# A change to a kernel

A Trainium2 kernel in Tile. Each change is traced through the code before it is run; then its result is given, and at the end why.

## The inputs

From the reference program:

~~~python
kernel_name = 'mk_gps_d1_gnn_r8_200d90'
~~~

The reference program's inputs, by name, type and shape:

~~~text
x: float32 [1250, 1024]
src: int32 [20000]
dst: int32 [20000]
edge_type_8: int32 [20000]
L0_gnn_weight: float32 [8, 1024, 1024]
L0_gnn_root: float32 [1024, 1024]
L0_gnn_bias: float32 [1024]
L0_gnn_w_gate: float32 [2048, 1024]
L0_gnn_b_gate: float32 [1024]
L0_mix_gamma: float32 [1024]
L0_mix_w_q: float32 [1024, 128]
L0_mix_w_kv: float32 [1024, 256]
L0_mix_w_out: float32 [128, 1024]
L0_ffn_w_gate: float32 [352, 1024]
L0_ffn_w_up: float32 [352, 1024]
L0_ffn_w_down: float32 [1024, 352]
~~~

## The kernel

This version passes the check below. Parts that the changes do not touch are left out, as marked.

~~~python
from contextlib import ExitStack
import concourse.bass as bass
import concourse.tile as tile
from concourse import mybir
from concourse._compat import with_exitstack
from concourse.masks import make_identity
F32 = mybir.dt.float32
F32R = mybir.dt.float32r
BF = mybir.dt.bfloat16
I32 = mybir.dt.int32
AF = mybir.ActivationFunctionType
ALU = mybir.AluOpType
AX = mybir.AxisListType
PSUM = bass.MemoryType.PSUM
DRAM = bass.MemoryType.DRAM
N, D, R, E, I = 1250, 1024, 8, 20000, 352
NB, BR = 10, 128
KC = D // 128
ET, EP = 160, 125
NHI = 10
ST = 157
ZERO = 128 * ST
MORE = 4096
H, DH = 8, 16
FIRST = 3
LAG = 2
EARLY = 140
FW = 5
SUMS = 5
PLAIN = 3
TOP = -4096
LOW = 2.0 ** -12
EXPONENT = 0x7F800000
STEP = 1.5 * 2.0 ** 22
BELOW = 1.0 - 2.0 ** -24
def block_rows(b):
    return slice(b * BR, min((b + 1) * BR, N))
def rows_of(b):
    return min(BR, N - b * BR)
@with_exitstack
def gps_layer(ctx: ExitStack, tc: tile.TileContext, x, src, dst, et, w_rel, w_root, bias,
              w_gate, b_gate, gamma, w_q, w_kv, w_out, f_gate, f_up, f_down, out):
    nc = tc.nc
    V, S, G, T = nc.vector, nc.scalar, nc.gpsimd, nc.tensor
    dram = ctx.enter_context(tc.tile_pool(name="dram", bufs=1, space=DRAM))
    const = ctx.enter_context(tc.tile_pool(name="const", bufs=1))
    psum = {}
    def psum_pools(stack, side="left", **bufs):
        for name, n in bufs.items():
            psum[name] = stack.enter_context(tc.tile_pool(name=f"ps_{name}", bufs=n, space=PSUM, side=side))
    HD = D // 2
    y_d = [dram.tile([R * N, HD], F32, name=f"y{i}_d") for i in range(2)]
    root_d = dram.tile([N, D], F32, name="root_d")
    gx_d = dram.tile([N, D], F32, name="gx_d")
    qkv_d = dram.tile([N, 384], F32, name="qkv_d")
    fgu_d = dram.tile([2 * I, D], F32, name="fgu_d")
    fdn_d = dram.tile([D, I], F32, name="fdn_d")
    seg_d = [dram.tile([ZERO + 1 + ST, HD], F32, name=f"seg{i}_d") for i in range(2)]
    lo_d = dram.tile([1, E], BF, name="lo_d")
    sort_d = dram.tile([128 * ST, 4], F32, name="sort_d")
    banks = [0]
    def mm_tile():
        banks[0] += 1
        return psum["more" if "more" in psum and banks[0] % 3 == 0 else "mm"].tile([128, 512], F32, name="mm")
    def tr_tile():
        return psum["tr"].tile([128, 4, 128], F32, name="tr")
    def sm_tile():
        return psum["sg" if "sg" in psum else "sm"].tile([128, 512], F32, name="sm")
    turn, turns = [0], [1]
    def evac(o, i):
        turn[0] ^= turns[0]
        if turn[0]:
            S.copy(o, i)
        else:
            V.tensor_copy(o, i)
    ident = const.tile([128, 128], F32, name="ident")
    make_identity(nc, ident)
    iota_n = const.tile([128, ST], F32, name="iota_n")
    G.iota(iota_n, pattern=[[1, ST]], base=0, channel_multiplier=0,
           allow_small_or_imprecise_dtypes=True)
    pidx = const.tile([128, 1], F32, name="pidx")
    G.iota(pidx, pattern=[[0, 1]], base=0, channel_multiplier=1,
           allow_small_or_imprecise_dtypes=True)
    shift = const.tile([BR, NB], F32, name="shift")
    eps = const.tile([128, 1], F32, name="eps")
    V.memset(eps, 1e-5)
    hdiff = const.tile([128, H], F32, name="hdiff")
    G.iota(hdiff, pattern=[[-DH, H]], base=0, channel_multiplier=1,
           allow_small_or_imprecise_dtypes=True)
    mask8 = const.tile([128, H], F32, name="mask8")
    V.tensor_scalar(mask8, hdiff, 0.0, None, op0=ALU.is_ge)
    V.scalar_tensor_tensor(mask8, hdiff, float(DH - 1), mask8, op0=ALU.is_le, op1=ALU.mult)
    rstd = const.tile([BR, NB], F32, name="rstd")
    rms = const.tile([BR, NB, 2], F32, name="rms")
# ... lines 95 to 97 left out
    node_at = const.tile([128, NHI], I32, name="node_at")
    def mean_rstd(pool, o, xt):
        n = xt.shape[0]
        bs = pool.tile([BR, 2, 6], F32, name="bs", bufs=2)[:n]
        for c in range(2):
            V.bn_stats(bs[:, c, :], xt[:, c * 512:(c + 1) * 512])
        V.bn_aggr(o, bs)
        S.activation(o[:, 1:2], o[:, 1:2], AF.Sqrt, bias=eps[:n])
        V.reciprocal(o[:, 1:2], o[:, 1:2])
    def normalize(o, xt, mr):
        V.tensor_scalar(o, xt, mr[:, 0:1], mr[:, 1:2], op0=ALU.subtract, op1=ALU.mult)
    def quantize(pool, o, xt, p, n, bufs=2, wide=D):
        nb = n // 16
        v3 = lambda t: t.rearrange("p (b c) -> p b c", c=16)
        sc = pool.tile([128, 2, D // 16], F32, name="q_sc", bufs=bufs)
        V.tensor_reduce(sc[:p, 0, :nb], v3(xt), AX.X, ALU.max, apply_absolute_value=True)
# ... lines 114 to 116 left out
        a_t = pool.tile([128, wide], F32, name="q_a", bufs=bufs)
        a = a_t[:p, :n]
        V.tensor_tensor(v3(a), v3(xt), sc[:p, 1, :nb][:, :, None].to_broadcast([p, nb, 16]), ALU.mult)
        m_t = pool.tile([128, wide], F32, name="q_m", bufs=bufs)
        m = m_t[:p, :n]
        V.tensor_scalar(m.bitcast(I32), a.bitcast(I32), EXPONENT, None, op0=ALU.bitwise_and)
        V.tensor_scalar(m, m, 1.0, STEP, op0=ALU.max, op1=ALU.mult)
# ... lines 124 to 126 left out
    def transpose_cols(o, xt, p, chunks, col):
        for g in range(0, len(chunks), 4):
            ps = tr_tile()
            part = chunks[g:g + 4]
            for j, (c0, c) in enumerate(part):
                T.transpose(ps[:c, j, :p], xt[:p, c0:c0 + c], ident[:p, :p])
            full = [j for j, (_, c) in enumerate(part) if c == 128]
            if full:
                evac(o[:, g:g + len(full), col:col + p], ps[:, :len(full), :p])
            for j, (_, c) in enumerate(part):
                if c != 128:
                    evac(o[:c, g + j, col:col + p], ps[:c, j, :p])
    D_CHUNKS = [(k * 128, 128) for k in range(KC)]
    I_CHUNKS = [(0, 128), (128, 128), (256, 96)]
    mid = ExitStack()
    ep = mid.enter_context(tc.tile_pool(name="ep", bufs=1, side="right"))
    late_r = ExitStack()
    yp = late_r.enter_context(tc.tile_pool(name="yp", bufs=2, side="right"))
    rawp = late_r.enter_context(tc.tile_pool(name="rawp", bufs=3, side="right"))
    topp = late_r.enter_context(tc.tile_pool(name="topp", bufs=2, side="right"))
    scattered = ExitStack()
    pp = scattered.enter_context(tc.tile_pool(name="pp", bufs=1, side="right"))
    limbs = ExitStack()
    with ExitStack() as front:
        psum_pools(front, mm=4, tr=2, sm=2)
        xp = front.enter_context(tc.tile_pool(name="xp", bufs=1, side="right"))
        wk = front.enter_context(tc.tile_pool(name="wk", bufs=11, side="right"))
        xnT = xp.tile([128, KC, N], F32, name="xnT")
        turn[0], turns[0] = 1, 0
        first_w = []
        with tc.tile_pool(name="ln", bufs=2) as ln:
            mv = ln.tile([BR, NB, 2], F32, name="mv", bufs=1)
            V.memset(mv, 1.0)
            for b in range(NB):
                n = rows_of(b)
                xt = ln.tile([BR, D], F32, name="xt", bufs=8)[:n]
                nc.sync.dma_start(xt, x[block_rows(b), :])
                if b == 1:
                    for k in range(KC):
                        first_w.append(wk.tile([128, HD], F32, name="wt"))
                        nc.sync.dma_start(first_w[k], w_rel[0, k * 128:(k + 1) * 128, :HD])
                bs = ln.tile([BR, 2, 6], F32, name="bs")[:n]
                for c in range(2):
# ... lines 170 to 178 left out
            V.tensor_tensor(rms[:, :, 0], rms[:, :, 0], rstd, ALU.mult)
            V.tensor_scalar(rms[:, :, 0], rms[:, :, 0], float(D), None, op0=ALU.mult)
            V.tensor_scalar(rms[:, :, 0], rms[:, :, 0], 1e-24, None, op0=ALU.max)
            S.activation(rms[:, :, 0], rms[:, :, 0], AF.Sqrt)
            V.reciprocal(rms[:, :, 0], rms[:, :, 0])
            V.tensor_scalar(rms[:, :, 0], rms[:, :, 0], float(D) ** 0.5, None, op0=ALU.mult)
            V.tensor_scalar(rms[:, :, 1], rms[:, :, 0], float(DH) ** -0.5, None, op0=ALU.mult)
        turns[0] = 1
        with (tc.tile_pool(name="so", bufs=1, side="right") as so,
              tc.tile_pool(name="sc", bufs=2, side="right") as sc):
            raw = {}
            for name, a in (("dst", dst), ("src", src), ("et", et)):
                raw[name] = so.tile([80, 2, EP], I32, name=f"raw_{name}")
                G.dma_start(raw[name], a.rearrange("(a b c) -> b a c", a=2, b=80))
            lo_i = so.tile([80, 2, EP], I32, name="lo_i")
            hi_i = so.tile([80, 2, EP], I32, name="hi_i")
            V.tensor_scalar(lo_i, raw["dst"], 127, None, op0=ALU.bitwise_and)
            V.tensor_scalar(hi_i, raw["dst"], 7, None, op0=ALU.logical_shift_right)
            lo_b = so.tile([80, 2, EP], BF, name="lo_b")
            V.tensor_copy(lo_b, lo_i)
            G.dma_start(lo_d.rearrange("o (a b c) -> b (o a) c", a=2, b=80), lo_b)
            fl = so.tile([80, 5, 2, EP], F32, name="fl")
            V.tensor_copy(fl[:, 0], lo_i)
            V.tensor_copy(fl[:, 1], hi_i)
            V.scalar_tensor_tensor(fl[:, 2], hi_i, float(R), raw["et"], op0=ALU.mult, op1=ALU.add)
            V.scalar_tensor_tensor(fl[:, 3], raw["et"], float(N), raw["src"], op0=ALU.mult, op1=ALU.add)
            V.tensor_copy(fl[:, 4], raw["dst"])
            lo = so.tile([EP, ET], F32, name="lo")
            hi = so.tile([EP, ET], F32, name="hi")
            hr = so.tile([EP, ET], F32, name="hr")
            dcol = so.tile([EP, ET], F32, name="dcol")
            pay = pp.tile([EP, ET, 4], F32, name="pay")
# ... lines 211 to 215 left out
            def onehot(o, n, val, t0, nt):
                V.tensor_tensor(o, iota_n[:EP, None, :n].to_broadcast([EP, nt, n]),
                                val[:, t0:t0 + nt][:, :, None].to_broadcast([EP, nt, n]), ALU.is_equal)
            CT = 10
            hist = so.tile([128, ET // CT, CT, NHI], F32, name="hist")
            cnt_ps = sm_tile()
            for c in range(ET // CT):
                t0 = c * CT
                olo = sc.tile([EP, CT, 128], BF, name="olo")
                ohi = sc.tile([EP, CT, NHI], BF, name="ohi")
                ohr = sc.tile([EP, CT, NHI * R], BF, name="ohr")
# ... lines 227 to 229 left out
                hp = psum["sm"].tile([128, CT, NHI], F32, name="sm")
# ... lines 231 to 237 left out
            grp = so.tile([128, ET // CT + 1, NHI], F32, name="grp")
# ... lines 239 to 242 left out
            tri = so.tile([128, 128], F32, name="tri")
# ... lines 244 to 246 left out
            first = so.tile([128, NHI + 1], F32, name="first")
# ... lines 248 to 250 left out
            def halves_of(v, shape, name):
                whole = so.tile(shape, I32, name=f"{name}_i")
                V.tensor_copy(whole, v)
                V.tensor_scalar(whole, whole, 127, None, op0=ALU.bitwise_and)
                lo_b = so.tile(shape, BF, name=f"{name}_lo")
                V.tensor_copy(lo_b, whole)
                hi_b = so.tile(shape, BF, name=f"{name}_hi")
                V.tensor_tensor(hi_b, v, lo_b, ALU.subtract)
                return hi_b, lo_b
            node_f = so.tile([128, 2, NHI], F32, name="node_f")
            V.tensor_scalar(node_f[:, 0], first[:, 1:], -1.0, float(ZERO + 1), op0=ALU.mult, op1=ALU.add)
            V.scalar_tensor_tensor(node_f[:, 1], deg, 0.0, node_f[:, 0], op0=ALU.is_equal, op1=ALU.mult)
            V.scalar_tensor_tensor(node_f[:, 1], first[:, 1:], -1.0, node_f[:, 1], op0=ALU.add, op1=ALU.add)
            V.tensor_copy(node_at, node_f[:, 1])
            tab = so.tile([128, NHI + NHI * R], F32, name="tab")
# ... lines 266 to 270 left out
            base = so.tile([128, ET // CT, CT, NHI], F32, name="base")
# ... lines 272 to 275 left out
            low = so.tile([128, 128], F32, name="low")
            V.tensor_scalar(low, iota_n[:, :128], pidx, None, op0=ALU.is_lt)
            got = so.tile([EP, 3, ET], F32, name="got")
            rank = so.tile([EP, ET], F32, name="rank")
            LT = 5
            for c in range(ET // LT):
                t0 = c * LT
                db = sc.tile([EP, LT * EP], I32, name="db")
                G.dma_start(db, bass.AP(tensor=dst.tensor, offset=dst.offset + t0 * EP,
                                       ap=[[0, EP], [1, LT * EP]]))
                lb = sc.tile([128, LT * EP], BF, name="lb")
                G.dma_start(lb, lo_d[:, t0 * EP:(t0 + LT) * EP].to_broadcast([128, LT * EP]))
                lT = sc.tile([128, LT * EP], BF, name="lT")
                V.tensor_scalar(lT, lb, pidx, None, op0=ALU.is_equal)
                msk = sc.tile([EP, LT, 2 * NHI + NHI * R], F32, name="msk")
# ... lines 291 to 293 left out
                ps = psum["sm"].tile([128, LT, 2 * NHI + NHI * R], F32, name="sm")
                for j in range(LT):
                    lt = lT[:, j * EP:(j + 1) * EP]
                    r0 = (t0 + j) * NHI
                    for i in range(2):
                        T.matmul(ps[:EP, j, :NHI], lt, base2[i][:, r0:r0 + NHI], start=(i == 0), stop=(i == 1))
                    for i in range(2):
                        T.matmul(ps[:EP, j, NHI:], lt, tab2[i], start=(i == 0), stop=(i == 1))
# ... lines 302 to 304 left out
                for j in range(LT):
                    eq = sc.tile([EP, EP], F32, name="eq")
# ... lines 307 to 312 left out
            pos = so.tile([EP, 2, ET], I32, name="pos")
            V.tensor_copy(pos[:, 0], rank)
            V.tensor_copy(pos[:, 1], got[:, 1])
            prow = so.tile([EP, 2, ET], I32, name="prow")
            ptile = so.tile([EP, 2, ET], I32, name="ptile")
            V.tensor_scalar(prow, pos, 127, None, op0=ALU.bitwise_and)
            V.tensor_scalar(ptile, pos, 7, None, op0=ALU.logical_shift_right)
            row = pp.tile([EP, ET], I32, name="row")
            V.scalar_tensor_tensor(row, prow[:, 0], float(ST), ptile[:, 0], op0=ALU.mult, op1=ALU.add)
            flag = so.tile([EP, ET], F32, name="flag")
            V.tensor_tensor(flag, ptile[:, 0], ptile[:, 1], ALU.is_equal)
            V.scalar_tensor_tensor(pay[:, :, 2], prow[:, 1], -127.0, flag, op0=ALU.add, op1=ALU.mult)
            V.tensor_scalar(pay[:, :, 2], pay[:, :, 2], 127.0, None, op0=ALU.add)
            V.tensor_tensor(flag, rank, got[:, 1], ALU.is_lt)
            V.scalar_tensor_tensor(pay[:, :, 3], flag, float(MORE), dcol, op0=ALU.mult, op1=ALU.add)
            pad = pp.tile([128, 4], F32, name="pad")
            V.memset(pad, 0.0)
            V.memset(pad[:, 3:4], float(2 * MORE))
            sv = sort_d.rearrange("(p t) c -> p t c", t=ST)
            last = E - 128 * (ST - 1)
            nc.sync.dma_start(sv[last:, ST - 1, :], pad[last:, :])
            for t in range(ET):
                st = G.indirect_dma_start(
# ... lines 336 to 339 left out
        def plain(r):
            held = first_w if r == 0 else []
            def piece(b):
                if b == 0 and r:
                    for k in range(KC):
                        held.append(wk.tile([128, HD], F32, name="wt"))
                        nc.sync.dma_start(held[k], w_rel[r, k * 128:(k + 1) * 128, :HD])
                n = rows_of(b)
                ps = mm_tile()
                for k in range(KC):
                    T.matmul(ps[:n], xnT[:, k, block_rows(b)], held[k], start=(k == 0), stop=(k == KC - 1))
                yt = yp.tile([BR, HD], F32, name="yt")[:n]
                S.copy(yt, ps[:n])
                S.dma_start(y_d[0][r * N + b * BR:r * N + b * BR + n, :], yt)
            return [lambda b=b: piece(b) for b in range(NB)]
        for r in range(PLAIN - 1):
            for p in plain(r):
                p()
        xl = limbs.enter_context(tc.tile_pool(name="xl", bufs=1))
        xH = xl.tile([128, KC, N], F32R, name="xH")
        xL = xl.tile([128, KC, N], F32R, name="xL")
        xD = xl.tile([128, KC, N], F32R, name="xD")
        xs = front.enter_context(tc.tile_pool(name="xs", bufs=3, side="right"))
        def x_limbs(k):
            for c0 in range(0, N, 512):
                c = min(512, N - c0)
                cs = slice(c0, c0 + c)
                h = xs.tile([128, 512], F32, name="h")
                lo = xs.tile([128, 512], F32, name="lo", tag="h")
                V.tensor_scalar(h[:, :c].bitcast(I32), xnT[:, k, cs].bitcast(I32), TOP, None, op0=ALU.bitwise_and)
                S.copy(xH[:, k, cs], h[:, :c])
                V.tensor_tensor(lo[:, :c], xnT[:, k, cs], h[:, :c], ALU.subtract)
                S.mul(xL[:, k, cs], lo[:, :c], 1.0 / LOW)
                V.scalar_tensor_tensor(xD[:, k, cs], lo[:, :c], -1.0 / LOW, h[:, :c], op0=ALU.mult, op1=ALU.add)
# ... lines 374 to 377 left out
    key = ep.tile([128, ST], I32, name="key")
    last_row = ep.tile([128, ST], F32, name="last_row")
    weight = ep.tile([128, ST], F32, name="weight")
    def sorted_edges(et_):
        sp = et_.tile([128, ST, 4], F32, name="sp")
        G.dma_start(sp, sort_d.rearrange("(p t) c -> p t c", t=ST))
        with tc.issue_after(anchor[0]):
            V.tensor_copy(key, sp[:, :, 0])
            V.tensor_copy(weight, sp[:, :, 1])
            V.tensor_copy(last_row, sp[:, :, 2])
    gathered_last = [None]
    def gather(nh, t):
        msg = em.tile([128, HD], F32, name="msg")
        gathered_last[0] = G.indirect_dma_start(
            out=msg[:, :], out_offset=None, in_=y_d[nh][:, :],
            in_offset=bass.IndirectOffsetOnAxis(ap=key[:, t:t + 1], axis=0)).ins
        return lambda: segments(nh, t, msg)
    def segments(nh, t, msg):
        sel = eo.tile([128, 128], F32R, name="sel")
        V.tensor_scalar(sel, iota_n[:, :128], last_row[:, t:t + 1], None, op0=ALU.is_equal)
        hi = eo.tile([128, HD], F32R, name="hi")
# ... lines 399 to 401 left out
        seg = eo.tile([128, HD], F32, name="seg", bufs=3)
        ps = sm_tile()
        T.matmul(ps, sel, hi, start=True, stop=False)
        T.matmul(ps, sel, lo, start=False, stop=True)
# ... lines 406 to 409 left out
    def ffn_rows(fq, w, dest, r0, n, c0, c):
        wt = fq.tile([128, HD], F32, name="fw")
        nc.sync.dma_start(wt[:n, :c], w[r0:r0 + n, c0:c0 + c])
        quantize(fq, wt[:n, :c], wt[:n, :c], n, c, bufs=1, wide=HD)
        nc.sync.dma_start(dest[r0:r0 + n, c0:c0 + c], wt[:n, :c])
    gm = ep.tile([128, KC], F32, name="gm")
    with nc.allow_non_contiguous_dma(reason="1024 scales, by partition"):
        nc.sync.dma_start(gm, gamma.rearrange("(k p) -> p k", p=128))
    def limb(job, k):
        raw = rawp.tile([128, HD], F32, name="raw")
        if job is QKV:
            V.memset(raw[:, 384:], 0.0)
            nc.sync.dma_start(raw[:, :128], w_q[k * 128:(k + 1) * 128, :])
            nc.sync.dma_start(raw[:, 128:384], w_kv[k * 128:(k + 1) * 128, :])
            V.tensor_scalar(raw[:, :384], raw[:, :384], gm[:, k:k + 1], None, op0=ALU.mult)
        else:
            nc.sync.dma_start(raw, job[0][k * 128:(k + 1) * 128, :])
        h = topp.tile([128, HD], F32, name="h")
        Wh, Wl, Wd = (wl.tile([128, HD], F32R, name=f"w{c}", tag="w") for c in "HLD")
        V.tensor_scalar(h.bitcast(I32), raw.bitcast(I32), TOP, None, op0=ALU.bitwise_and)
        S.copy(Wh, h)
        V.tensor_tensor(Wl, raw, h, ALU.subtract)
        V.scalar_tensor_tensor(Wd, Wl.bitcast(F32), -1.0 / LOW, h, op0=ALU.mult, op1=ALU.add)
        return Wh, Wl, Wd
    sums = ctx.enter_context(ExitStack())
    psum_pools(sums, "right", sg=2)
    with ExitStack() as main:
        wl = main.enter_context(tc.tile_pool(name="wl", bufs=26))
        psum_pools(main, ab=6)
        cols = [slice(0, HD), slice(HD, D)]
        QKV = (None, qkv_d, None)
# ... lines 441 to 446 left out
        def product(i, beside, from_=0, to_=9):
            job, held = jobs[i], held_of[i]
            _, dest, line = job
            n = dest.shape[1]
            if line is not None:
                rows_line = bias_p.tile([128, HD], F32, name="line")
                nc.sync.dma_start(rows_line, line[None, :].to_broadcast([128, HD]))
            def more(k):
                if i + 1 < len(jobs) and k < KC:
                    held_of[i + 1].append(limb(jobs[i + 1], k))
            def piece(blocks, last):
                ab = [[psum["ab"].tile([128, HD], F32, name="ab") for _ in range(2)] for _ in blocks]
                if last:
                    more(0)
                for k in range(KC):
                    Wh, Wl, Wd = held[k]
                    for (pa, pb), b in zip(ab, blocks):
                        ns, p = block_rows(b), rows_of(b)
                        T.matmul(pa[:p, :n], xH[:, k, ns], Wh[:, :n], start=(k == 0), stop=False)
                        T.matmul(pa[:p, :n], xL[:, k, ns], Wl[:, :n], start=False, stop=(k == KC - 1))
                        T.matmul(pb[:p, :n], xD[:, k, ns], Wd[:, :n], start=(k == 0), stop=(k == KC - 1))
                    if last:
                        more(k + 1)
                for (pa, pb), b in zip(ab, blocks):
                    p = rows_of(b)
                    yt = yp.tile([BR, HD], F32, name="yt")[:p]
                    S.mul(yt[:, :n], pa[:p, :n], 1.0 + LOW)
                    made = V.scalar_tensor_tensor(yt[:, :n], pb[:p, :n], -LOW, yt[:, :n], op0=ALU.mult, op1=ALU.add)
                    if i == R - PLAIN - 2:
                        anchor[0] = made.ins
                    if job is QKV:
                        V.tensor_scalar(yt[:, :128], yt[:, :128], rms[:p, b, 1:2], None, op0=ALU.mult)
                        V.tensor_scalar(yt[:, 128:n], yt[:, 128:n], rms[:p, b, 0:1], None, op0=ALU.mult)
                    if line is not None:
                        V.tensor_tensor(yt, yt, rows_line[:p], ALU.add)
                    S.dma_start(dest[block_rows(b), :], yt[:, :n])
            groups = [(0, 1)] + [(b,) for b in range(2, NB)]
            done = 0
            for j, g in enumerate(groups):
                piece(g, j == len(groups) - 1)
                while done < len(beside) and done * (to_ - from_) < len(beside) * (j + 1 - from_):
                    beside[done]()
                    done += 1
        def share(things, i, of):
            return things[len(things) * i // of:len(things) * (i + 1) // of]
        held_of[0] += [limb(jobs[0], k) for k in range(KC)]
        n0 = R - PLAIN
        with tc.tile_pool(name="fq", bufs=1, side="right") as fq:
            zero = fq.tile([128, HD], F32, name="zero")
            tc.keep_in_program_order(V.memset(zero, 0.0))
            def zeros(i):
                S.dma_start(seg_d[i][ZERO:ZERO + 128, :], zero)
                S.dma_start(seg_d[i][ZERO + 128:, :], zero[:1 + ST - 128])
            todo = [(w, fgu_d[i * I:(i + 1) * I, :], r0, n, c0, HD) for i, w in enumerate((f_gate, f_up))
                    for r0, n in I_CHUNKS for c0 in (0, HD)]
            todo += [(f_down, fdn_d, r0, n, 0, I) for r0, n in D_CHUNKS]
            todo = [lambda a=a: ffn_rows(fq, *a) for a in todo]
            todo += [lambda i=i: zeros(i) for i in range(2)]
            for i in range(n0):
                product(i, share(todo, i, n0), 1, 7)
        with tc.tile_pool(name="et", bufs=1, side="right") as et_:
            sorted_edges(et_)
        scattered.close()
        em = late_r.enter_context(tc.tile_pool(name="em", bufs=4, side="right"))
        eo = late_r.enter_context(tc.tile_pool(name="eo", bufs=2, side="right"))
        bias_p = late_r.enter_context(tc.tile_pool(name="bias_p", bufs=1, side="right"))
        waiting = []
        def message(nh, t):
            if t < ST:
                waiting.append(gather(nh, t))
            if t >= LAG:
                waiting.pop(0)()
        def messages(nh, t0, t1):
            return [lambda t=t: message(nh, t) for t in range(t0, t1)]
        tiles = messages(0, 0, ST + LAG)
        for i in range(R):
            product(n0 + i, share(tiles, i, R))
        tiles = messages(1, 0, EARLY)
        for i in range(5):
            product(n0 + R + i, share(tiles, i, 5))
    limbs.close()
    psum_pools(ctx, mm=4, tr=2)
    keep = ctx.enter_context(tc.tile_pool(name="keep", bufs=1))
    ld = ctx.enter_context(tc.tile_pool(name="ld", bufs=2))
    mx = ctx.enter_context(tc.tile_pool(name="mx", bufs=1))
    wg = keep.tile([128, KC, D], F32, name="wg")
    mixT = keep.tile([128, N], F32, name="mixT")
    wo = keep.tile([128, D], F32, name="wo")
    wguT = keep.tile([128, KC, 2 * I], F32, name="wguT")
    wdT = keep.tile([128, 3, D], F32, name="wdT")
    qkv = mx.tile([BR, NB, 385], F32, name="qkv")
    qn, kv = qkv[:, :, :128], qkv[:, :, 128:]
    rl = mx.tile([128, 264], F32, name="rl")
    ones = mx.tile([128, 128], F32, name="ones")
    V.memset(ones, 1.0)
    crow = mx.tile([1, 136], F32, name="crow")
    xf = mx.tile([BR, NB, 4], F32, name="xf")
    V.tensor_scalar(xf[:, :, 0], rstd, 1.0, None, op0=ALU.add)
    V.tensor_copy(xf[:, :, 1], shift)
    V.tensor_scalar(xf[:, :, 2], rstd, -1.0, None, op0=ALU.mult)
    V.tensor_scalar(xf[:, :, 3], shift, -1.0, None, op0=ALU.mult)
    bd = mx.tile([128, 512], F32, name="bd")
    mask2 = mx.tile([128, 2], F32, name="mask2")
    V.tensor_reduce(mask2, mask8.rearrange("p (c h) -> p h c", h=2), AX.X, ALU.add)
    halves = [(nh, slice(nh * HD, (nh + 1) * HD)) for nh in range(2)]
    m8 = lambda n: mask8[:, :, None].to_broadcast([128, H, n])
    h3 = lambda a: a.rearrange("p (h d) -> p h d", h=H)
    nums, loaded, last_num = {}, {}, [None]
    def loads(b, q):
        loaded[b] = [ld.tile([BR, D], F32, name=name)[:rows_of(b)] for name in ("xt", "rt", "gx", "u")]
        return [lambda o=o, a=a: q.dma_start(o, a[block_rows(b), :])
                for o, a in zip(loaded[b], (x, root_d, gx_d))]
    def nodes(b, nh):
        G.indirect_dma_start(
            out=loaded[b][3][:, halves[nh][1]], out_offset=None, in_=seg_d[nh][:, :],
            in_offset=bass.IndirectOffsetOnAxis(ap=node_at[:rows_of(b), b:b + 1], axis=0))
    def mix_num(b):
        pt = tr_tile()
        n = rows_of(b)
        T.transpose(pt[:, 0, :n], qn[:n, b, :], ident[:n, :n])
        qT = mx.tile([128, BR], F32, name="qT", bufs=2)[:, :n]
        S.copy(qT, pt[:, 0, :n])
        q3 = h3(qn[:n, b, :])
        num = mx.tile([BR, H, DH], F32, name="num", bufs=2)[:n]
        pss = [mm_tile() for _ in range(4)]
        for c, ps in enumerate(pss):
            T.matmul(ps[:n], qT[32 * c:32 * c + 32], bd[32 * c:32 * c + 32], start=True, stop=True)
        for c, ps in enumerate(pss):
            prod = mx.tile([BR, 2, DH, DH], F32, name="prod", bufs=2)[:n]
            V.tensor_tensor(prod, ps[:n].rearrange("p (h e i) -> p h e i", h=2, e=DH),
                            q3[:, 2 * c:2 * c + 2, None, :].to_broadcast([n, 2, DH, DH]), ALU.mult)
            V.tensor_reduce(num[:, 2 * c:2 * c + 2], prod, AX.X, ALU.add)
        ps = mm_tile()
        T.matmul(ps[:n, :264], qT, rl, start=True, stop=False)
        T.matmul(ps[:n, 128:264], ones[:1, :n], crow, start=False, stop=True)
        V.tensor_tensor(num, num, h3(ps[:n, 128:256]), ALU.add)
        kq = mx.tile([BR, H, DH], F32, name="kq")[:n]
        V.tensor_tensor(kq, h3(ps[:n, :128]), q3, ALU.mult)
        den = mx.tile([BR, H], F32, name="den")[:n]
        V.tensor_reduce(den, kq, AX.X, ALU.add)
        V.tensor_tensor(den, den, ps[:n, 256:264], ALU.add)
        V.tensor_scalar(den, den, 1e-5, None, op0=ALU.max)
        V.reciprocal(den, den)
        last_num[0] = V.tensor_tensor(num, num, den[:, :, None].to_broadcast([n, H, DH]), ALU.mult).ins
        nums[b] = num
    def mix_transposed(b):
        num = nums.pop(b)
        pt = tr_tile()
        n = rows_of(b)
        T.transpose(pt[:, 0, :n], num.rearrange("p h e -> p (h e)"), ident[:n, :n])
        S.copy(mixT[:, block_rows(b)], pt[:, 0, :n])
    first_gates = []
    def gate_half(nh, u, uT):
        n, cs = BR, halves[nh][1]
        transpose_cols(uT, u[:, cs], n, D_CHUNKS[:4], 0)
        for ps, (_, ms) in zip(first_gates, halves):
            for k in range(4):
                T.matmul(ps[:n], uT[:, k, :n], wg[:, 4 * nh + k, ms], start=(nh + k == 0), stop=(nh + k == 4))
    def gate_first():
        first_gates.extend(sm_tile() for _ in range(2))
        _, rt, _, u = loaded[0]
        with tc.issue_after(gathered_last[0]):
            V.tensor_tensor(u[:, :HD], rt[:, :HD], u[:, :HD], ALU.add)
        gate_half(0, u, mx.tile([128, 4, BR], F32, name="uT0"))
    with ExitStack() as late:
        op = late.enter_context(tc.tile_pool(name="op", bufs=1))
        pb = late.enter_context(tc.tile_pool(name="pb", bufs=4))
        fw = late.enter_context(tc.tile_pool(name="fw", bufs=FW))
        V.memset(kv[:, :, 256:257], 1.0)
        full, rest_n = (NB - 1) * BR, N - (NB - 1) * BR
        nc.sync.dma_start(qkv[:, :NB - 1, :384], qkv_d[:full, :].rearrange("(b p) c -> p b c", p=BR))
        nc.sync.dma_start(qkv[:rest_n, NB - 1, :384], qkv_d[full:, :])
        def mix_sums():
            ps = mm_tile()
            for b in range(NB):
                T.matmul(ps[:, :257], kv[:rows_of(b), b, :128], kv[:rows_of(b), b, :], start=(b == 0), stop=(b == NB - 1))
            V.scalar_tensor_tensor(h3(rl[:, :128]), h3(ps[:, :128]), 0.5, m8(DH), op0=ALU.mult, op1=ALU.mult)
            V.tensor_tensor(h3(rl[:, 128:256]), h3(ps[:, 128:256]), m8(DH), ALU.mult)
            V.tensor_scalar(rl[:, 256:264], mask8, ps[:, 256:257], None, op0=ALU.mult)
            ps = mm_tile()
            for b in range(NB):
                T.matmul(ps[:1, :128], ones[:rows_of(b), :1], kv[:rows_of(b), b, 128:256], start=(b == 0), stop=(b == NB - 1))
            V.tensor_copy(crow[:, :128], ps[:1, :128])
            V.memset(crow[:, 128:], float(N))
        bd_ps = []
        def mix_pairs(b):
            if b == 0:
                bd_ps.append(mm_tile())
            ps, n = bd_ps[0], rows_of(b)
            kks = []
            for c in range(4):
                kk = pb.tile([BR, 2, DH, DH], F32, name="kk")[:n]
                ck = kv[:n, b, c * 32:c * 32 + 32].rearrange("p (h i) -> p h i", h=2)
                cv = kv[:n, b, 128 + c * 32:128 + c * 32 + 32].rearrange("p (h e) -> p h e", h=2)
                V.tensor_tensor(kk, ck[:, :, None, :].to_broadcast([n, 2, DH, DH]),
                                cv[:, :, :, None].to_broadcast([n, 2, DH, DH]), ALU.mult)
                kks.append(kk.rearrange("p h e i -> p (h e i)"))
            for c, kk in enumerate(kks):
                T.matmul(ps[32 * c:32 * c + 32], kv[:n, b, 32 * c:32 * c + 32], kk,
                         start=(b == 0), stop=(b == NB - 1))
            if b == NB - 1:
                V.scalar_tensor_tensor(
                    bd.rearrange("p (h x) -> p h x", h=2), ps.rearrange("p (h x) -> p h x", h=2), 0.5,
                    mask2[:, :, None].to_broadcast([128, 2, 256]), op0=ALU.mult, op1=ALU.mult)
        B2 = ST - 128
        sp = op.tile([128, ST, 4], F32, name="sp")
        nc.sync.dma_start(sp, sort_d.rearrange("(p t) c -> p t c", t=ST))
        ends_at, is_end = sp[:, :, 3], ident[:, 127:128]
        ends = op.tile([128, ST + 1], F32, name="ends")
        mine = op.tile([128, 2, 2], F32, name="mine")
        end_m = op.tile([128, 128], F32, name="end_m")
        goes = op.tile([128, ST], F32, name="goes")
        osel = op.tile([128, 2, ST], F32, name="osel")
        row_f = op.tile([128, 4, 2], F32, name="row_f")
        next_end = op.tile([128, 2], F32, name="next_end")
        orow = op.tile([128, 2], I32, name="orow")
        def open_rows():
            V.memset(ends[:, ST:], -1.0)
            V.memset(mine, -1.0)
            V.memset(next_end, float(1 + ST - 1))
            V.tensor_copy(end_m, is_end.to_broadcast([128, 128]))
            ps = sm_tile()
            T.matmul(ps[:, :ST], end_m, ends_at, start=True, stop=True)
            V.tensor_copy(ends[:, :ST], ps[:, :ST])
            ps = sm_tile()
            for i in range(2):
                for j in range(2):
                    n = min(128, ST - 128 * i - j)
                    T.matmul(ps[:n, 2 * i + j:2 * i + j + 1], ends_at[:, 128 * i + j:128 * i + j + n], is_end,
                             start=True, stop=True)
                    V.tensor_copy(mine[:n, i, j:j + 1], ps[:n, 2 * i + j:2 * i + j + 1])
            ps = sm_tile()
            for i, n in enumerate((128, B2 - 1)):
                T.matmul(ps[:n, i:i + 1], last_row[:, 128 * i + 1:128 * i + 1 + n], ident[:, 0:1], start=True, stop=True)
                V.tensor_copy(next_end[:n, i:i + 1], ps[:n, i:i + 1])
            V.tensor_tensor(goes, ends[:, :ST], ends[:, 1:], ALU.not_equal)
            V.scalar_tensor_tensor(goes, ends[:, :ST], float(MORE), goes, op0=ALU.is_ge, op1=ALU.mult)
            for i, n in enumerate((128, B2)):
                V.scalar_tensor_tensor(osel[:n, i, :], ends[:n, :ST], mine[:n, i, 0:1], goes[:n],
                                       op0=ALU.is_equal, op1=ALU.mult)
            V.tensor_tensor(row_f[:, 0], mine[:, :, 0], mine[:, :, 1], ALU.not_equal)
            V.scalar_tensor_tensor(row_f[:, 0], mine[:, :, 0], float(MORE), row_f[:, 0], op0=ALU.is_ge, op1=ALU.mult)
            for i in range(2):
                V.tensor_scalar(row_f[:, 1, i:i + 1], pidx, float(ZERO + 1 + 128 * i), None, op0=ALU.add)
                V.tensor_scalar(row_f[:, 2, i:i + 1], pidx, 128.0, float(128 * (128 * i + 1)), op0=ALU.mult, op1=ALU.add)
            V.tensor_tensor(row_f[:, 2], row_f[:, 2], next_end, ALU.add)
            V.tensor_tensor(row_f[:, 2], row_f[:, 2], row_f[:, 1], ALU.subtract)
            V.tensor_tensor(row_f[:, 2], row_f[:, 2], row_f[:, 0], ALU.mult)
            V.tensor_tensor(row_f[:, 3], row_f[:, 2], row_f[:, 1], ALU.add)
            V.tensor_copy(orow, row_f[:, 3])
        def rows127(nh):
            return seg_d[nh][:ZERO, :].rearrange("(t p) c -> t p c", p=128)[:, 127, :]
        s1, s2 = {}, [op.tile([128, HD], F32, name=f"s2{nh}") for nh in range(2)]
        for nh in range(2):
            V.memset(s2[nh][:B2], 0.0)
        def open_add(nh, i, n, ps):
            osum = op.tile([128, HD], F32, name="osum", bufs=2)
            evac(osum[:n], ps[:n])
            return G.indirect_dma_start(
                out=seg_d[nh][:, :], out_offset=bass.IndirectOffsetOnAxis(ap=orow[:n, i:i + 1], axis=0),
                in_=osum[:n, :], in_offset=None, compute_op=ALU.add).ins
        def open_first(nh):
            s1[nh] = op.tile([128, HD], F32, name="s1")
            G.dma_start(s1[nh], rows127(nh)[:128])
            ps = mm_tile()
            T.matmul(ps, osel[:, 0, :128], s1[nh], start=True, stop=True)
            added = open_add(nh, 0, 128, ps)
            if nh == 1:
                tc.add_to_no_dep_group("open", added)
        def open_rest_rows(nh):
            G.dma_start(s2[nh][:B2 - 1], rows127(nh)[128:ST - 1])
        def open_rest(nh):
            ps = mm_tile()
            T.matmul(ps[:B2], osel[:, 0, 128:], s1[nh], start=True, stop=False)
            T.matmul(ps[:B2], osel[:B2, 1, 128:], s2[nh][:B2], start=False, stop=True)
            open_add(nh, 1, B2, ps)
        def ffn_weight(q, src, r0, n, c0, wide, o, chunks, col):
            wt = fw.tile([128, HD], F32, name="fw")
            q.dma_start(wt[:n, :wide], src[r0:r0 + n, c0:c0 + wide])
            return lambda: transpose_cols(o[:, c0 // 128:, :], wt, n, chunks, col)
        weights = [(fgu_d[i * I:(i + 1) * I, :], r0, n, c0, HD, wguT, D_CHUNKS[:4], i * I + r0)
                   for i in range(2) for r0, n in I_CHUNKS for c0 in (0, HD)]
        weights += [(fdn_d, r0, n, 0, I, wdT, I_CHUNKS, r0) for r0, n in D_CHUNKS]
        behind = loads(0, G)
        behind += [lambda k=k: G.dma_start(wg[:, k:k + 2, :], w_gate[k * 128:(k + 2) * 128, :].rearrange(
            "(k p) n -> p k n", p=128)) for k in range(0, KC, 2)]
        behind += loads(1, G)
        there = []
        rest = [mix_sums, open_rows, lambda: (open_first(0), open_rest_rows(0), open_rest(0), open_first(1))]
        rest += [lambda b=b: mix_pairs(b) for b in range(NB)]
        done = EARLY
        for i, p in enumerate(rest):
            p()
            while done < ST + LAG and (done - EARLY) * len(rest) < (i + 1) * (ST + LAG - EARLY):
                message(1, done)
                done += 1
            if i >= 3:
                with tc.issue_after(gathered_last[0]):
                    behind.pop(0)()
                if len(there) < FW:
                    there.append(ffn_weight(S, *weights[len(there)]))
        turn[0], turns[0] = 1, 0
        steps = []
        for b in range(FIRST):
            steps.append(lambda b=b: mix_num(b))
            if b:
                steps.append(lambda b=b: mix_transposed(b - 1))
            for w in range(len(weights) * b // FIRST, len(weights) * (b + 1) // FIRST):
                steps.append(lambda w=w: (there[w] if w < FW else ffn_weight(nc.sync, *weights[w]))())
        with tc.issue_after(gathered_last[0]):
            for b in range(2):
                nodes(b, 0)
            open_rest_rows(1)
        for p in steps[:SUMS]:
            p()
        open_rest(1)
        gate_first()
        for p in steps[SUMS:]:
            p()
        nc.sync.dma_start(wo, w_out)
    first_nums = last_num[0]
    late_r.close()
    mid.close()
    wk = ctx.enter_context(tc.tile_pool(name="wk", bufs=1))
    def block(b):
        rows, n = block_rows(b), rows_of(b)
        if b not in loaded:
            for p in loads(b, nc.sync):
                p()
        xt, rt, gx, u = loaded[b]
        with tc.issue_after(gathered_last[0]):
            for nh in range(0 if b >= 2 else 1, 2):
                nodes(b, nh)
        sx = wk.tile([BR, D], F32, name="sx", bufs=2)[:n]
        S.activation(sx, xt, AF.Identity, bias=xf[:n, b, 1:2], scale=xf[:n, b, 0:1])
        uT = wk.tile([128, KC, BR], F32, name="uT", bufs=2)
        gates = []
        if b == 0:
# ... lines 785 to 787 left out
            gate_half(1, u, uT)
        else:
            with tc.issue_after(first_nums):
                V.tensor_tensor(u, rt, u, ALU.add)
# ... lines 792 to 794 left out
        for nh, cs in halves:
            if b:
                gates.append(mm_tile())
                for k in range(KC):
                    T.matmul(gates[nh][:n], uT[:, k, :n], wg[:, k, cs], start=(k == 0), stop=(k == KC - 1))
            V.tensor_tensor(gx[:, cs], gates[nh][:n], gx[:, cs], ALU.add)
            pm = mm_tile()
            T.matmul(pm[:n], mixT[:, rows], wo[:, cs], start=True, stop=True)
            V.tensor_tensor(sx[:, cs], pm[:n], sx[:, cs], ALU.add)
        V.scalar_tensor_tensor(gx, u, xf[:n, b, 3:4], gx, op0=ALU.add, op1=ALU.mult)
        x1 = wk.tile([BR, D], F32, name="x1", bufs=3)[:n]
        V.tensor_tensor(x1, sx, gx, ALU.add)
        mr = wk.tile([BR, 3], F32, name="mr", bufs=2)[:n]
        mean_rstd(wk, mr[:, :2], x1)
        V.scalar_tensor_tensor(mr[:, 2:3], mr[:, 0:1], -1.0, mr[:, 1:2], op0=ALU.mult, op1=ALU.mult)
        x2 = wk.tile([BR, D], F32, name="x2", bufs=2)[:n]
        S.activation(x2, x1, AF.Identity, bias=mr[:, 2:3], scale=mr[:, 1:2])
        quantize(wk, x2, x2, n, D, bufs=1)
        return x1, x2
    def hidden(x1, x2):
        n = x1.shape[0]
        xqT = wk.tile([128, KC, BR], F32, name="xqT")
        transpose_cols(xqT, x2, n, D_CHUNKS, 0)
        pg, pu = mm_tile(), mm_tile()
        for i, ps in enumerate((pg, pu)):
            for k in range(KC):
                T.matmul(ps[:n, :I], xqT[:, k, :n], wguT[:, k, i * I:(i + 1) * I],
                         start=(k == 0), stop=(k == KC - 1))
        hs = wk.tile([BR, I], F32, name="hs", bufs=2)[:n]
        S.activation(hs, pg[:n, :I], AF.Silu)
        V.tensor_tensor(hs, pu[:n, :I], hs, ALU.mult)
        hq = wk.tile([BR, I], F32, name="hq", bufs=2)[:n]
        quantize(wk, hq, hs, n, I, bufs=1)
        return x1, hq
    def finish(b, x1, hq):
        n = x1.shape[0]
        hT = wk.tile([128, 3, BR], F32, name="hT", bufs=2)
        transpose_cols(hT, hq, n, I_CHUNKS, 0)
        for nh, cs in halves:
            ps = mm_tile()
            for k, (_, c) in enumerate(I_CHUNKS):
                T.matmul(ps[:n], hT[:c, k, :n], wdT[:c, k, cs], start=(k == 0), stop=(k == 2))
            V.tensor_tensor(x1[:, cs], ps[:n], x1[:, cs], ALU.add)
        S.dma_start(out[block_rows(b), :], x1)
    ahead, hidden_rows = {}, {}
    for i in range(NB + 2):
        if i < NB:
            ahead[i] = block(i)
        if i == 0:
            sums.close()
            psum_pools(ctx, "right", more=2)
        if i and i + FIRST - 1 < NB:
            mix_num(i + FIRST - 1)
        if i and i + FIRST - 2 < NB:
            mix_transposed(i + FIRST - 2)
        if 0 <= i - 1 < NB:
            hidden_rows[i - 1] = hidden(*ahead.pop(i - 1))
        if i >= 2:
            finish(i - 2, *hidden_rows.pop(i - 2))
_INS = ['x', 'src', 'dst', 'edge_type_8', 'L0_gnn_weight', 'L0_gnn_root', 'L0_gnn_bias', 'L0_gnn_w_gate',
        'L0_gnn_b_gate', 'L0_mix_gamma', 'L0_mix_w_q', 'L0_mix_w_kv', 'L0_mix_w_out', 'L0_ffn_w_gate',
        'L0_ffn_w_up', 'L0_ffn_w_down']
_OUTS = [((1250, 1024), 'float32')]
def kernel(**inputs):
# ... lines 859 to 863 left out
    for name in _INS:
        a = _np.ascontiguousarray(inputs[name])
        arrays[f"in_{name}_dram"] = a
        args.append(nc.dram_tensor(f"in_{name}_dram", a.shape, mybir.dt.from_np(a.dtype), kind="ExternalInput").ap())
    for i, (shape, dtype) in enumerate(_OUTS):
        dt = mybir.dt.from_np(_np.dtype(dtype))
        args.append(nc.dram_tensor(f"out_{i}_dram", shape, dt, kind="ExternalOutput").ap())
    with tile.TileContext(nc) as tc:
        gps_layer(tc, *args)
    r = _run(nc, [arrays], core_ids=[0])
    return r.results[0]["out_0_dram"]
~~~

## The check

Each version is built for the chip and then run in the instruction-level simulator with its race detector on. The run must end, and the outputs must be finite and agree with the reference within bounds. A version can fail by a data race, a semaphore race, a deadlock, NaN or inf, wrong values, a read of memory that it has not written, or a refusal by the build. The simulator fills memory that was never written with NaN and refuses most reads of bytes that still belong to an earlier tile. Tile gives a tile its slot at its first write; tiles of one tag take their slots in the order in which the code first writes them, while other ready work may be reordered; a deadlock over slots is found when the kernel is built.

## Change 1, to the kernel above

~~~diff
--- before.py
+++ after.py
@@ -522,7 +522,14 @@
         for i in range(R):
             product(n0 + i, share(tiles, i, R))
         tiles = messages(1, 0, EARLY)
+        kv_early = []
         for i in range(5):
+            if i == 4:
+                for b in range(5):
+                    t = rawp.tile([128, HD], F32, name="raw") if b < 3 else topp.tile([128, HD], F32, name="h")
+                    V.memset(t[:, 256:257], 1.0)
+                    nc.sync.dma_start(t[:, :256], qkv_d[block_rows(b), 128:384])
+                    kv_early.append(t[:, :257])
             product(n0 + R + i, share(tiles, i, 5))
     limbs.close()
     psum_pools(ctx, mm=4, tr=2)
@@ -612,22 +619,32 @@
         op = late.enter_context(tc.tile_pool(name="op", bufs=1))
         pb = late.enter_context(tc.tile_pool(name="pb", bufs=4))
         fw = late.enter_context(tc.tile_pool(name="fw", bufs=FW))
-        V.memset(kv[:, :, 256:257], 1.0)
+        V.memset(qkv[:, 5:, 384:385], 1.0)
         full, rest_n = (NB - 1) * BR, N - (NB - 1) * BR
-        nc.sync.dma_start(qkv[:, :NB - 1, :384], qkv_d[:full, :].rearrange("(b p) c -> p b c", p=BR))
-        nc.sync.dma_start(qkv[:rest_n, NB - 1, :384], qkv_d[full:, :])
-        def mix_sums():
-            ps = mm_tile()
-            for b in range(NB):
-                T.matmul(ps[:, :257], kv[:rows_of(b), b, :128], kv[:rows_of(b), b, :], start=(b == 0), stop=(b == NB - 1))
-            V.scalar_tensor_tensor(h3(rl[:, :128]), h3(ps[:, :128]), 0.5, m8(DH), op0=ALU.mult, op1=ALU.mult)
-            V.tensor_tensor(h3(rl[:, 128:256]), h3(ps[:, 128:256]), m8(DH), ALU.mult)
-            V.tensor_scalar(rl[:, 256:264], mask8, ps[:, 256:257], None, op0=ALU.mult)
-            ps = mm_tile()
-            for b in range(NB):
-                T.matmul(ps[:1, :128], ones[:rows_of(b), :1], kv[:rows_of(b), b, 128:256], start=(b == 0), stop=(b == NB - 1))
-            V.tensor_copy(crow[:, :128], ps[:1, :128])
-            V.memset(crow[:, 128:], float(N))
+        by_block = lambda r0, r1, c: qkv_d[r0:r1, :c].rearrange("(b p) c -> p b c", p=BR)
+        sums_ps = []
+        def kv_in():
+            nc.sync.dma_start(qkv[:, 5:NB - 1, :384], by_block(5 * BR, full, 384))
+            nc.sync.dma_start(qkv[:rest_n, NB - 1, :384], qkv_d[full:, :])
+            nc.sync.dma_start(qn[:, :5, :], by_block(0, 5 * BR, 128))
+        def kv_of(b, c0, c1):
+            n = rows_of(b)
+            return kv_early[b][:n, c0:c1] if b < 5 else kv[:n, b, c0:c1]
+        def mix_sums(b0, b1):
+            if b0 == 0:
+                sums_ps.extend(mm_tile() for _ in range(2))
+            ps, pc = sums_ps
+            for b in range(b0, b1):
+                T.matmul(ps[:, :257], kv_of(b, 0, 128), kv_of(b, 0, 257), start=(b == 0), stop=(b == NB - 1))
+            for b in range(b0, b1):
+                T.matmul(pc[:1, :128], ones[:rows_of(b), :1], kv_of(b, 128, 256),
+                         start=(b == 0), stop=(b == NB - 1))
+            if b1 == NB:
+                V.scalar_tensor_tensor(h3(rl[:, :128]), h3(ps[:, :128]), 0.5, m8(DH), op0=ALU.mult, op1=ALU.mult)
+                V.tensor_tensor(h3(rl[:, 128:256]), h3(ps[:, 128:256]), m8(DH), ALU.mult)
+                V.tensor_scalar(rl[:, 256:264], mask8, ps[:, 256:257], None, op0=ALU.mult)
+                V.tensor_copy(crow[:, :128], pc[:1, :128])
+                V.memset(crow[:, 128:], float(N))
         bd_ps = []
         def mix_pairs(b):
             if b == 0:
@@ -636,13 +653,13 @@
             kks = []
             for c in range(4):
                 kk = pb.tile([BR, 2, DH, DH], F32, name="kk")[:n]
-                ck = kv[:n, b, c * 32:c * 32 + 32].rearrange("p (h i) -> p h i", h=2)
-                cv = kv[:n, b, 128 + c * 32:128 + c * 32 + 32].rearrange("p (h e) -> p h e", h=2)
+                ck = kv_of(b, c * 32, c * 32 + 32).rearrange("p (h i) -> p h i", h=2)
+                cv = kv_of(b, 128 + c * 32, 128 + c * 32 + 32).rearrange("p (h e) -> p h e", h=2)
                 V.tensor_tensor(kk, ck[:, :, None, :].to_broadcast([n, 2, DH, DH]),
                                 cv[:, :, :, None].to_broadcast([n, 2, DH, DH]), ALU.mult)
                 kks.append(kk.rearrange("p h e i -> p (h e i)"))
             for c, kk in enumerate(kks):
-                T.matmul(ps[32 * c:32 * c + 32], kv[:n, b, 32 * c:32 * c + 32], kk,
+                T.matmul(ps[32 * c:32 * c + 32], kv_of(b, 32 * c, 32 * c + 32), kk,
                          start=(b == 0), stop=(b == NB - 1))
             if b == NB - 1:
                 V.scalar_tensor_tensor(
@@ -732,8 +749,9 @@
             "(k p) n -> p k n", p=128)) for k in range(0, KC, 2)]
         behind += loads(1, G)
         there = []
-        rest = [mix_sums, open_rows, lambda: (open_first(0), open_rest_rows(0), open_rest(0), open_first(1))]
-        rest += [lambda b=b: mix_pairs(b) for b in range(NB)]
+        rest = [lambda: (mix_sums(0, 5), mix_pairs(0)), lambda: (kv_in(), open_rows()), lambda: (open_first(0), open_rest_rows(0), open_rest(0), open_first(1))]
+        rest += [lambda b=b: mix_pairs(b) for b in range(1, 5)]
+        rest += [lambda: (mix_sums(5, NB), mix_pairs(5))] + [lambda b=b: mix_pairs(b) for b in range(6, NB)]
         done = EARLY
         for i, p in enumerate(rest):
             p()
~~~

### Trace

1. The hunks in order.
 - Hunk 1: before the last of the five closing products, five tiles are taken (three of tag `raw` in `rawp`, two of tag `h` in `topp`). Column 256 is set to 1, columns 0:256 are loaded from `qkv_d[.., 128:384]`, and views go into `kv_early`.
 - Hunk 2: the ones memset narrows to blocks 5 to 9. The `qkv` load moves into `kv_in`, in three DMAs. `mix_sums` is split by block range and holds two `mm` banks.
 - Hunk 3: `mix_pairs` reads through `kv_of`.
 - Hunk 4: `rest` is rebuilt. The loop beneath it, which drives `message`, `behind` and `there`, is unchanged.

2. Hunk 1, slots. `rawp` has bufs=3 and `topp` bufs=2, so five tiles fill both pools. Does any later `limb` ask for `raw` or `h`? `limb` is called for `jobs[0]` and inside `more`, under `if i + 1 < len(jobs)`. The products run i = 0..4, 5..12 and 13..17. The limbs for job 17 are made in the last piece of product 16, before the `if i == 4` block. Product 17 makes limbs only if a job 18 existed, and no product consumes one. The five tiles therefore wait only for old limb readers (the masking `V.tensor_scalar`, `S.copy`, the subtract, the `Wd` op), which depend on nothing new. No slot cycle appears here.

3. Hunk 1, contents. `rows_of(b)` is 128 for b = 0..4, so each `t` is written on all 128 partitions: 0:256 by DMA and 256 by memset. `kv` begins at column 128 of `qkv`, so K lands at 0:128, V at 128:256 and the one at 256, as `kv_of` expects. The load reads `qkv_d` before product 17 is issued, so the QKV job must have an index of at most 16. The job list (lines 441 to 446) is left out; its order cannot be settled here and no finding rests on it.

4. Lifetime of `kv_early`. Both pools belong to `late_r`, which closes after `steps`. The last reader is `mix_pairs(4)` in `rest`, ahead of `late_r.close()`. That closes.

5. Hunk 2, loads. `by_block(640, 1152, 384)` gives [128, 4, 384] for `qkv[:, 5:9, :384]`. The rest is 98 rows for block 9. `by_block(0, 640, 128)` gives [128, 5, 128] for `qn[:, :5, :]`. `kv` of blocks 0 to 4 is no longer loaded; the readers of `kv` are `mix_sums` and `mix_pairs`, both through `kv_of`, which sends b < 5 to `kv_early`. `mix_num` reads only `qn`, written for all ten blocks. `kv_in` stands in `rest[1]`, before `mix_sums(5, NB)`. The bytes have writers.

6. Hunk 2, PSUM. `ps`, `pc` and the `mix_pairs` bank are now live together: three of four `mm` banks. `open_first(0)`, `open_rest(0)` and `open_first(1)` each need one more, and `open_add` evacuates it with `evac(osum[:n], ps[:n])` before the next. Is that a deadlock? Slots come from a free pool, and the fourth bank is freed by an evacuation that needs none of the held banks. `mix_sums(5, NB)` needs `kv_in` data, the ones column and tiles written earlier, and takes no new `mm` bank. No cycle follows. The accumulation groups `ps`, `pc` and `bd_ps` are in separate banks, so a `start` in one does not clear another's bits; the Trainium skill's PSUM page bounds the clear to one 2 KiB bank. Within `bd_ps`, the four groups write 32c:32c+32, one quadrant each.

7. Operands. `kv_of(b, 32*c, 32*c+32)` is [n, 32] in SBUF against `kk` [n, 512], both starting at partition 0; the output starts at 32c. `ones[:n, :1]` against [n, 128] gives one row in `pc`. The VectorE reads of `kv_early` tiles start at partition 0 like `kk`. Nothing illegal is seen.

8. Hunk 4, order. `rest[0]` is `mix_sums(0, 5)` with `mix_pairs(0)`; `rest[1]` is `kv_in` with `open_rows`; `rest[2]` holds the open sums; then come pairs 1..4 (4 items), the combined sums and pair 5 (1 item), and pairs 6..9 (4 items). Each block occurs once, with `start` at 0 and `stop` at 9.

9. Count of `rest`: 3 + 4 + 1 + 4 = 12 items. Before the change it was 3 + 10 = 13. What in the loop depends on that count?
 - Messages: `(done - EARLY) * len(rest) < (i + 1) * (ST + LAG - EARLY)`. At i = 11 this is (done - 140) * 12 < 12 * 19, so `done` reaches 159 and all tiles are sent. Closed.
 - `there`: filled from i = 3 up to `FW` = 5, reached at i = 7. Closed.
 - `behind.pop(0)()` runs once for each i >= 3: now i = 3..11, nine pops; formerly i = 3..12, ten.

10. Length of `behind`: `loads(0, G)` gives 3, the `wg` list over k = 0, 2, 4, 6 gives 4, `loads(1, G)` gives 3: ten. With nine pops, one callable stays in the list. The order is xt, rt, gx for block 0; four `wg` pieces; xt, rt, gx for block 1. The one left is `G.dma_start(gx of block 1, gx_d[block_rows(1), :])`.

11. Is that load made elsewhere? `behind` has no other printed use. `block(1)` has `if b not in loaded`, but `loaded[1]` was set when `loads(1, G)` was called to build the list, whether or not its lambdas ran. So block 1 skips its loads. Parts of `block` (785 to 787, 792 to 794) are left out; the printed path contains no substitute load.

12. Consequence. `xt, rt, gx, u = loaded[1]`; then `V.tensor_tensor(gx[:, cs], gates[nh][:n], gx[:, cs], ALU.add)` reads a `gx` tile that has no earlier write. Its first write is this same add. The slot beneath it is the second of `ld`'s two `gx` slots, never filled before, since block 0 took the other. The bytes are unwritten, and NaN would then run into `x1` and `out` for rows 128 to 255.

13. Ranking. The missing `gx` load follows from fixed Python counts and holds on every schedule. The unseen job order remains only a possibility. The forecast is a read of a never-written tile in block 1, with NaN as its later effect if the read itself were not caught.

Verdict before the run: it reads memory that it has not written, or goes out of bounds (chance of passing: 3 in 100).

### Result

The version read memory that it had not written, or went out of bounds.

~~~text
RuntimeError: Attempt to read data for sbuf tensor gx_15284 (id: 2719) accessed memory that's potentially conflicting with
  - xD_3161 (line 361, id: 446)
~~~

## Trying a fix

Steps 9 to 12 found it: `gx_15284` is block 1's unloaded `gx`, and `xD_3161` (id 446), allocated at line 361, previously owned its bytes. Ten pops are needed. Splitting the combined `rest` item restores thirteen items and their pacing, where a later drain would leave twelve.

~~~diff
--- before.py
+++ after.py
@@ -752,5 +752,5 @@
         rest = [lambda: (mix_sums(0, 5), mix_pairs(0)), lambda: (kv_in(), open_rows()), lambda: (open_first(0), open_rest_rows(0), open_rest(0), open_first(1))]
         rest += [lambda b=b: mix_pairs(b) for b in range(1, 5)]
-        rest += [lambda: (mix_sums(5, NB), mix_pairs(5))] + [lambda b=b: mix_pairs(b) for b in range(6, NB)]
+        rest += [lambda: mix_sums(5, NB)] + [lambda b=b: mix_pairs(b) for b in range(5, NB)]
         done = EARLY
         for i, p in enumerate(rest):
~~~

The list has 3 + 4 + 1 + 5 = 13 items, so i = 3..12 pops all ten loads, including block 1's `gx`. Messages still reach 159. Block order and accumulation flags are unchanged, and at most three `mm` banks stay held while the fourth rotates. No new tile is added. The remaining risk is a second fault behind the first, in the left-out job order or in values that the aborted run never compared. Chance of passing: 91 in 100.

The patched version passed the check.

The run confirms that ten pops and the restored `gx` load let the version pass, with no second fault behind it; it was not run on a chip. The patch cures the fault and gives up only the pairing of `mix_pairs(5)` with `mix_sums(5, NB)`. The early tiles, the split sums and `kv_in` stay. The loop still ties the length of `behind` to that of `rest`, and nothing checks that `behind` is empty when the loop ends.

## Why change 1 failed

A load written as a callable in `behind` is made only when the loop pops it, and the loop pops once for each `rest` item from i = 3. Thirteen items protected these lines before the change: they gave exactly ten pops. The refusal of earlier bytes is the simulator's rule; the missing load is in the code. A chip would be harmed too (not run): nothing printed brings `gx_d` into that tile, so the gate for rows 128 to 255 would use stale bytes.

The trace in hindsight. The forecast was right about the failing read, and steps 9 to 11 decided it. Step 12 is false where it says "The bytes are unwritten, and NaN would then run into `x1`": the message shows that the bytes had been `xD`'s, so they belong to an earlier tile and the read itself is refused. That the `ld` slot had held no earlier `gx` does not make its memory fresh. Step 13 repeats the slip where it gives NaN as the later effect. Step 3 left the job order open because `jobs` is left out; the patched version keeps the early `qkv_d` load and passes, so that doubt and the slot questions of steps 2 and 6 are settled for the check.

To carry over. When a change alters the number of items of a list whose loop also pops a second list, recount the pops against that list's length, and check whether the leftover load is already marked as made, as `loaded[1]` was here.
